# A change to a kernel

A Trainium2 kernel in raw Bass. Each change is traced through the code before it is run; then its result is given, and at the end why.

## The inputs

From the reference program:

~~~python
kernel_name = 'mk_perceiver_d1_seqx_r4_6a655e'
~~~

The reference program's inputs, by name, type and shape:

~~~text
x: float32 [32, 64, 256]
ctx_1024: float32 [32, 1601, 256]
L0_attn_Wr: float32 [256, 256]
L0_attn_Wk: float32 [256, 256]
L0_attn_Wv: float32 [256, 256]
L0_attn_Ww: float32 [256, 256]
L0_attn_Wo: float32 [256, 256]
L0_ffn_gate_w: float32 [8, 256]
L0_ffn_w1: float32 [8, 704, 256]
L0_ffn_w2: float32 [8, 256, 704]
L0_ffn_w3: float32 [8, 704, 256]
L0_ffn_sw1: float32 [704, 256]
L0_ffn_sw2: float32 [256, 704]
L0_ffn_sw3: float32 [704, 256]
~~~

## The kernel

This version passes the check below. Parts that the changes do not touch are left out, as marked.

~~~python
from contextlib import ExitStack
import numpy as np
import concourse.bass as bass
from concourse import mybir
F32 = mybir.dt.float32
F16 = mybir.dt.float16
BF16 = mybir.dt.bfloat16
I32 = mybir.dt.int32
U32 = mybir.dt.uint32
ALU = mybir.AluOpType
ACT = mybir.ActivationFunctionType
AX = mybir.AxisListType
P = 128
B, T, D = 32, 64, 256
N = 1601
KC = D // P
TILES = B * T // P
# ... lines 18 to 20 left out
GROUPS = B // GB
STEPS = T + SEGS - 1
# ... lines 23 to 28 left out
UNITS = QUARTERS * TILES
GUNITS = UNITS // GROUPS
GTILES = TILES // GROUPS
LOADS = 2 * TILES
# ... lines 33 to 37 left out
CHUNKS = B * T // CH
CTILES = CH // P
E, HID = 8, 704
HH = HID // 2
HC3 = -(-HH // P)
# ... lines 43 to 49 stand in the diff
LW = L + 1
DISTS = 4
TIE = 2.0 ** -36
PASSED = 4096.0
HALVES = 2 * CODES
CODE_SLOTS = STEPS + 1
HALF_RSQRT_MAGIC = float(0x5F3759DF - 0x00800000)
# ... lines 57 to 60 left out
FEW_ROWS = 8
# ... lines 62 to 68 left out
BACK_INCS = 1 + 3 * STEPS + (STEPS - T)
def bc(ap, n, at):
    ap = ap.unsqueeze(at)
    return ap.to_broadcast([n if k == at else s for k, s in enumerate(ap.shape)])
# ... lines 73 to 110 left out
def ctx_value(n):
    half = LOADS // GROUPS
# ... lines 113 to 156 left out
RUNS = [[("shared", t) for t in range(0, 4)], [("shared", t) for t in range(4, 8)],
        [("shared", t) for t in range(8, 12)], [("routed", t) for t in range(MOE_TILES)], [("shared", t) for t in range(12, 16)]]
FIRST = [sum(len(r) for r in RUNS[:n]) for n in range(len(RUNS))]
SHARES = [14, 15] + list(range(14))
UNIT_OF = {unit: FIRST[n] + j for n, r in enumerate(RUNS) for j, unit in enumerate(r)}
def build(nc, x, ctx_nat, ctx_tr, wr_t, wk, wv_t, ww_t, wo_t, gate_t, w1_t, w3_t, w2_t, out):
    stack = ExitStack()
    with stack:
        sem = lambda name: stack.enter_context(nc.semaphore(name))
        psum = [stack.enter_context(nc.psum_tensor(f"bank{i}", [P, 512], F32)) for i in range(8)]
# ... lines 167 to 169 left out
        returned = nc.dram_tensor("returned", (2 * B * T + 2 + MOE_TILES * P, D), F32).ap()
        cursor = [nc.sbuf_base + (-nc.sbuf_base) % 32]
        def place(name, free, dt=F32):
            size = int(np.prod(free)) * mybir.dt.size(dt)
            at = cursor[0]
            cursor[0] += size + (-size) % 32
            assert cursor[0] <= nc.sbuf_usable_end, (name, cursor[0], nc.sbuf_usable_end)
            return nc.alloc_sbuf_tensor_at(name, [P] + list(free), dt, offset=at)
        def zone(size):
            at = cursor[0]
            cursor[0] += size + (-size) % 32
            return at
        ident = place("ident", [P])
        ones = place("ones", [P])
        before = place("before", [P])
        blocks = place("blocks", [P])
        row2 = place("row2", [LW], F16)
        lane_i = place("lane_i", [1], I32)
        seg_i = place("seg_i", [1], I32)
        seg, shift_rows, tiny = place("seg", [1]), place("shift_rows", [1]), place("tiny", [1])
        magic, last, unpassed = place("magic", [1]), place("last", [1]), place("unpassed", [1])
        start = place("start", [1])
        inject_at = cursor[0]
        inject = place("inject", [STEPS])
        after = cursor[0]
        cursor[0] = inject_at
        goal = place("goal", [MOE_TILES], U32)
# ... lines 197 to 203 stand in the diff
        stats = place("stats", [4, 6])
        mv = place("mv", [CTILES, 2])
        ln_a, ln_b, ln_c, ln_d = (place(f"ln_{c}", [CTILES]) for c in "abcd")
        beyond = place("beyond", [LW])
        passed_at = cursor[0]
        passed = place("passed", [LW])
        after = cursor[0]
        cursor[0] = passed_at
        row1 = place("row1", [L])
        cursor[0] = after
        rms, rms2, rooting = place("rms", [CTILES]), place("rms2", [CTILES]), place("rooting", [1])
        lg, sc, top8 = place("lg", [CTILES, E]), place("sc", [CTILES, E]), place("top8", [CTILES, 8])
        idx, ssum, den = place("idx", [CTILES, 8], U32), place("ssum", [CTILES]), place("den", [CTILES])
        idxf = place("idxf", [CTILES, 2])
# ... lines 218 to 224 stand in the diff
        PATH = ROWS_RING * CTH * D * 4 + 3 * CTH * P * 4 + GB * T * 2 + CT * P * 2
        HALF_TILES = 2 * (2 * HH + HC3 * P) * 4
        table_at = [zone(max(TABLE, PATH + HALF_TILES)), zone(TABLE)]
        work_at = cursor[0]
        W_UP, W_DN = 2 * KC * HID * 4, 2 * HC3 * D * 4
        end_at = nc.sbuf_usable_end // 32 * 32
        kept_at = end_at - (W_UP + W_DN + 2 * KC * CH * 4)
        def at(offset):
            cursor[0] = offset
        at(lat_at)
        latT = place("latT", [KC, B * T])
# ... lines 236 to 242 left out
        lat, latn = place("lat", [TILES, D]), [place(f"latn{i}", [CTILES, D]) for i in range(2)]
        more_ctxT = [place(f"ctxT{i}", [2, KC, HC]) for i in (2, 3)]
        assert cursor[0] <= table_at[1] + TABLE
        far = place("far", [PAD])
        assert cursor[0] <= table_at[1] + TABLE
# ... lines 248 to 272 left out
        hidT = [place(f"hidT{i}", [HC3, P]) for i in range(2)]
# ... lines 274 to 276 left out
        w_r, w_v, w_w, w_o, w_ks = (place(n, [KC, D]) for n in ("w_r", "w_v", "w_w", "w_o", "w_ks"))
        w_g = place("w_g", [KC, E])
        hT = place("hT", [KC, CH])
        gate_at = cursor[0]
        gate_r, decay = place("gate_r", [CH]), place("decay", [CH])
        kv, val = place("kv", [KC, CH]), place("val", [KC, CH])
        assert cursor[0] <= kept_at, (cursor[0], kept_at)
        mix, mix2 = kv, val
        at(cursor[0] - KC * CH * 4)
        hn = place("hn", [CTILES, D])
        at(gate_at)
        w_k = place("w_k", [KC, D])
        at(kept_at)
        ws_up, ws_dn = place("ws_up", [2, KC, HID]), place("ws_dn", [2 * HC3, D])
        h2T = [place(f"h2T{i}", [KC, CH]) for i in range(2)]
        at(table_at[0])
        w_dn = place("w_dn", [E, 2 * HC3, D])
        assert cursor[0] <= table_at[0] + PATH
        at(table_at[1])
        w_up = place("w_up", [E, 2, KC, HID])
        moe_at = cursor[0]
        src = [place(f"src{i}", [D]) for i in range(3)]
        srcT = [place(f"srcT{i}", [KC, P]) for i in range(2)]
        y_sb = [place(f"y_sb{i}", [D]) for i in range(2)]
        at(table_at[1])
        back = place("back", [TILES, 2, D])
# ... lines 303 to 310 stand in the diff
        tile_of, place_of = place("tile_of", [TILES, 2], F16), place("place_of", [TILES, 2], F16)
        at_place = [place(f"at_place{i}", [CTILES, P], F16) for i in range(4)]
        in_tile = [place(f"in_tile{i}", [CTILES, MOE_TILES], F16) for i in range(4)]
        assert cursor[0] <= kept_at
        early = (align_end - table_at[1]) // W_UP
        built, set_up = sem("built"), sem("set_up")
        lat_in = [sem(f"lat_in{c}") for c in range(CHUNKS)]
        ln, ln_root = sem("ln"), sem("ln_root")
        bb_done, lat_crossed, lat_turned = sem("bb_done"), sem("lat_crossed"), sem("lat_turned")
        ctx_in = [sem(f"ctx_in{i}") for i in range(4)]
        cleared, squared, ctx_read, product = sem("cleared"), sem("squared"), sem("ctx_read"), sem("product")
        z_dve, z_act, rooted, refined = sem("z_dve"), sem("z_act"), sem("rooted"), sem("refined")
        slope_dve, slope_act, dist_done = sem("slope_dve"), sem("slope_act"), sem("dist_done")
        dist_out = [sem(f"dist_out{i}") for i in range(DISTS)]
        filled, padded, table_in = sem("filled"), sem("padded"), sem("table_in")
        step_done, stayed, gapped, barred, edged, coded, back_done, termed, spread = (
            sem(n) for n in ("step_done", "stayed", "gapped", "barred", "edged", "coded", "back_done", "termed", "spread"))
        numbered, shaped, terms_kept, terms_in = sem("numbered"), sem("shaped"), sem("terms_kept"), sem("terms_in")
        x_in = sem("x_in")
        rows_in = [sem(f"rows_in{i}") for i in range(ROWS_RING)]
        weighed, folded, masked, rows_read, added = (
            sem(n) for n in ("weighed", "folded", "masked", "rows_read", "added"))
        rec_in, shared_in, up_in, dn_in = sem("rec_in"), sem("shared_in"), sem("up_in"), sem("dn_in")
        ks_found, ks_done = sem("ks_found"), sem("ks_done")
        h_crossed, h_turned, projected, gated, decayed, valued = (
            sem(n) for n in ("h_crossed", "h_turned", "projected", "gated", "decayed", "valued"))
        scaled, kv_done, scanned, mixed, mixed2 = (sem(n) for n in ("scaled", "kv_done", "scanned", "mixed", "mixed2"))
        rms_found, rms_in, rms_root, rms_done = sem("rms_found"), sem("rms_in"), sem("rms_root"), sem("rms_done")
        attended, x_added = sem("attended"), sem("x_added")
        latents2_out = sem("latents2_out")
        h2_crossed, h2_turned, gate_found, gate_own, gate_exp, exped = (
            sem(n) for n in ("h2_crossed", "h2_turned", "gate_found", "gate_own", "gate_exp", "exped"))
        slots_built, slots_own, counted, hot, placed, order_known = (
# ... lines 344 to 349 stand in the diff
        back_in = [sem(f"back_in{c}") for c in range(CHUNKS)]
        shared_added, result = sem("shared_added"), sem("result")
        BUILT = 17
        SET_UP = 11
        TABLE_IN = 16 * sum(1 if pair == first else -(-STEPS // FEW_ROWS) for pair, first in LOADED_WITH.items())
# ... lines 355 to 357 left out
        counts, totals = psum[5][:, 0:TILES * E], psum[5][:, TILES * E:2 * TILES * E]
        places = [psum[5][:, 2 * TILES * E + k * MOE_TILES:2 * TILES * E + (k + 1) * MOE_TILES] for k in range(2)]
# ... lines 360 to 364 left out
        def shared_x(t, k):
            return h2T[t // CTILES % 2][:, k, t % CTILES * P:(t % CTILES + 1) * P]
        def gpsimd_program(e):
            heads = blocks[:, :].rearrange("p (h c) -> p h c", c=HD)
            iota = lambda tile_, pattern, first, step: e.iota(
                tile_, pattern, base=first, channel_multiplier=step, allow_small_or_imprecise_dtypes=True)
            e.memset(ident[:, :], 0.0).then_inc(built, 1)
            e.wait_ge(built, 1)
            e.affine_select(out=ident[:, :], in_=ident[:, :], compare_op=ALU.not_equal, fill=1.0, base=0,
                            pattern=[[-1, P]], channel_multiplier=1).then_inc(built, 1)
            e.iota(lane_i[:, :], [[0, 1]], base=0, channel_multiplier=1).then_inc(built, 1)
            iota(row1[:, :], [[1, L]], 1, 0).then_inc(built, 1)
            iota(inject[:, :], [[1, STEPS]], 0, 0).then_inc(built, 1)
            iota(expert_io[:, :], [[1, GB]], 0, 0).then_inc(built, 1)
# ... lines 379 to 389 left out
            e.memset(ones[:, :], 1.0).then_inc(built, 1)
# ... lines 391 to 403 left out
            e.wait_ge(bb_done, TILES)
            iota(made_low[:, :], [[2, CT * P]], 2 - MID, 0).then_inc(numbered, 1)
            e.wait_ge(lat_turned, 2 * CHUNKS)
            e.wait_ge(bb_done, TILES)
# ... lines 408 to 411 left out
            clear_table(1)
            e.wait_ge(gate_own, GATE_OWN * CHUNKS)
            iota(tile_io[:, :], [[1, MOE_TILES]], 0, 0).then_inc(slots_built, 1)
            iota(tile_no[:, :], [[1, MOE_TILES]], 0, 0).then_inc(slots_built, 1)
# ... lines 416 to 441 stand in the diff
            ln_n, gate_n, slot_n = Tally(), Tally(), Tally()
            e.wait_ge(built, BUILT)
            e.tensor_single_scalar(seg_i[:, :], lane_i[:, :], SEGS - 1, ALU.bitwise_and).then_inc(set_up, 1)
            e.wait_ge(set_up, 1)
            e.tensor_copy(seg[:, :], seg_i[:, :]).then_inc(set_up, 1)
            e.wait_ge(set_up, 2)
            e.tensor_scalar(start[:, :], seg[:, :], 0.0, BIG, ALU.is_gt, ALU.mult).then_inc(set_up, 1)
            e.tensor_scalar(shift_rows[:, :], seg[:, :], float(L), None, ALU.mult).then_inc(set_up, 1)
            e.tensor_scalar(inject[:, :], inject[:, :], seg[:, 0:1], None, ALU.subtract).then_inc(set_up, 1)
            e.tensor_scalar(last[:, :], seg[:, :], float(SEGS - 1), 4 * PASSED, ALU.is_ge, ALU.mult).then_inc(set_up, 1)
            e.wait_ge(set_up, 6)
            e.tensor_scalar(row2[:, 0:L], row1[:, :], shift_rows[:, 0:1], 2.0, ALU.add, ALU.mult).then_inc(set_up, 1)
            e.tensor_scalar(inject[:, :], inject[:, :], float(T), 2.0 * N + 1, ALU.is_ge, ALU.mult).then_inc(set_up, 1)
# ... lines 455 to 458 left out
            def layer_norm(n, from_, to):
# ... lines 460 to 475 left out
                e.tensor_tensor(ln_d[:, :], ln_b[:, :], ln_d[:, :], ALU.subtract).then_inc(ln, 1)
# ... lines 477 to 485 left out
                for t in range(CTILES):
                    e.tensor_scalar(to[:, t, :], from_[:, t, :], mv[:, t, 0:1], ln_c[:, t:t + 1],
                                    ALU.subtract, ALU.mult).then_inc(ln, 1)
# ... lines 489 to 505 left out
            def distance_refine(u):
# ... lines 507 to 509 left out
                e.tensor_tensor(zi, zi, root2[i][:, 0:nq], ALU.subtract).then_inc(refined, 1)
# ... lines 511 to 543 left out
            def code_final(g, q):
# ... lines 545 to 547 left out
                rows = code[g][:, k0:k0 + n, 0:LW]
                e.tensor_tensor(rows, stays[i][:, 0:n, :], rows, ALU.subtract).then_inc(coded, 1)
# ... lines 550 to 599 left out
            def row_features():
                n = Tally()
                e.tensor_single_scalar(lane_b[:, :], lane_i[:, :], SEGS.bit_length() - 1,
                                       ALU.logical_shift_right).then_inc(shaped, 1)
# ... lines 604 to 609 left out
                e.scalar_tensor_tensor(pick_c[:, :], pick[:, 4:5], -64.0, pick[:, 5:6], ALU.mult, ALU.subtract).then_inc(shaped, 1)
# ... lines 611 to 635 left out
            def path_features(g):
# ... lines 637 to 640 left out
                e.stream_shuffle(lim, threshold[g][:, 0:T + 1], FIRST_LANE).then_inc(termed, 1)
# ... lines 642 to 644 left out
                e.tensor_tensor(lohi, beyond[:, 0:T], beyond[:, 1:T + 1], ALU.mult).then_inc(termed, 1)
                e.tensor_scalar(sums, beyond[:, 0:T], pick[:, 0:1], pick_c[:, 0:1], ALU.mult, ALU.add).then_inc(termed, 1)
                e.wait_ge(termed, n(2))
                e.tensor_scalar(high[:, :], lohi, 1.0 / 64, None, ALU.mult).then_inc(termed, 1)
                e.scalar_tensor_tensor(sums, beyond[:, 1:T + 1], pick[:, 1:2], sums, ALU.mult, ALU.add).then_inc(termed, 1)
                e.wait_ge(termed, n(2))
                e.scalar_tensor_tensor(low, high[:, :], -64.0, lohi, ALU.mult, ALU.add).then_inc(termed, 1)
                e.scalar_tensor_tensor(sums, high[:, :], pick[:, 2:3], sums, ALU.mult, ALU.subtract).then_inc(termed, 1)
# ... lines 653 to 657 left out
                e.tensor_tensor(path_terms[:, :, :], bc(feature[:, :], GB, 1), bc(own[:, :], T, 2), ALU.mult).then_inc(spread, 1)
            def add_rows(pairs):
                for pair in pairs:
# ... lines 661 to 665 left out
                    e.tensor_tensor(xr[:, pair, :], xr[:, pair, :], psum[pair % 2][:, 0:D], ALU.add).then_inc(added, 1)
                    yield
            def recurrence(c):
# ... lines 669 to 679 left out
                for oc in range(KC):
# ... lines 681 to 685 left out
                    e.memset(decay[:, 0:CH:T], 0.0).then_inc(scaled, 1)
# ... lines 687 to 697 left out
                e.tensor_scalar(rms[:, :], psum[4][:, 0:CTILES], 1.0 / D, EPS_RMS, ALU.mult, ALU.add).then_inc(rms_in, 1)
# ... lines 699 to 717 left out
            def choose(c):
                t0 = c * CTILES
                e.wait_ge(gate_found, c + 1)
                e.tensor_copy(lg[:, :, :], psum[5][:, 0:CTILES * E].rearrange("p (t e) -> p t e", e=E)).then_inc(gate_own, 1)
                e.wait_ge(gate_own, gate_n())
                e.tensor_reduce(ssum[:, :], lg[:, :, :], AX.X, ALU.max).then_inc(gate_own, 1)
                e.wait_ge(gate_own, gate_n())
                e.tensor_tensor(lg[:, :, :], lg[:, :, :], bc(ssum[:, :], E, 2), ALU.subtract).then_inc(gate_own, 1)
# ... lines 726 to 728 left out
                e.tensor_reduce(ssum[:, :], sc[:, :, :], AX.X, ALU.add).then_inc(gate_own, 1)
# ... lines 730 to 732 left out
                e.tensor_tensor(sc[:, :, :], sc[:, :, :], bc(ssum[:, :], E, 2), ALU.mult).then_inc(gate_own, 1)
# ... lines 734 to 746 left out
                for k in range(2):
                    e.tensor_tensor(chosen[:, k, t0:t0 + CTILES, :], bc(expert_io[:, 0:E], CTILES, 1),
                                    idxf[:, :, k:k + 1].to_broadcast([P, CTILES, E]), ALU.is_equal).then_inc(gate_own, 1)
                e.wait_ge(gate_own, gate_n())
                e.tensor_tensor(weight[:, t0:t0 + CTILES, :], top8[:, :, 0:2], bc(den[:, :], 2, 2), ALU.mult).then_inc(gate_own, 1)
                gate_n(3)
                assert gate_n.n == GATE_OWN * (c + 1)
            def gate_hidden(h):
# ... lines 755 to 759 left out
                e.tensor_tensor(hid[i][:, :], psum[2 * i + 1][:, 0:HH], act_s[i][:, :], ALU.mult).then_inc(hid_done, 1)
            def turn_hidden(h):
                i, r = h % 2, HH - FULL * P
                e.wait_ge(hidT_act, h + 1)
                if h >= 2:
                    e.wait_ge(downed, h - 1)
                e.tensor_copy(hidT[i][0:r, FULL, :], psum[6][0:r, FULL * P:(FULL + 1) * P]).then_inc(hidT_dve, 1)
            def take_output(kind, t):
                n = UNIT_OF[kind, t]
                e.wait_ge(downed, 2 * n + 2)
                if kind == "shared":
                    if t >= 14:
                        e.wait_ge(shared_added, 2 * SHARES.index(t) + 2)
                    e.tensor_tensor(xr[:, t, :], xr[:, t, :], psum[7][:, 0:D], ALU.add).then_inc(y_done, 1)
                else:
# ... lines 775 to 778 left out
                    e.tensor_copy(y_sb[t % 2][:, :], psum[7][:, 0:D]).then_inc(y_done, 1)
# ... lines 780 to 795 left out
            def last_recurrence():
                c, t0 = CHUNKS - 1, TILES - CTILES
                first = [2 * UNIT_OF["shared", t] for t in range(8, 12)]
                e.wait_ge(added, TILES)
# ... lines 800 to 806 left out
                for oc in range(KC):
# ... lines 808 to 811 left out
                    e.memset(decay[:, 0:CH:T], 0.0).then_inc(scaled, 1)
# ... lines 813 to 822 left out
                e.tensor_scalar(rms[:, :], psum[6][:, 0:CTILES], 1.0 / D, EPS_RMS, ALU.mult, ALU.add).then_inc(rms_in, 1)
# ... lines 824 to 830 left out
                e.wait_ge(x_added, TILES)
# ... lines 832 to 844 left out
                for n in range(2 * CHUNKS):
# ... lines 846 to 849 left out
                    elif n == 5:
                        take_output("shared", 10)
# ... lines 852 to 856 left out
                take_output("shared", 11)
            def slots():
# ... lines 859 to 861 left out
                e.wait_ge(slots_own, slot_n())
# ... lines 863 to 865 left out
                slot_n(2)
                yield
                e.wait_ge(counted, 2)
                e.tensor_copy(tot_e[:, :, :], totals.rearrange("p (t e) -> p e t", e=E)).then_inc(slots_own, 1)
                e.wait_ge(slots_own, slot_n())
# ... lines 871 to 898 stand in the diff
                    e.tensor_tensor(prod[:, :, :], chosen[:, k, :, :], base[:, :, :], ALU.mult).then_inc(slots_own, 1)
                    e.wait_ge(slots_own, slot_n())
# ... lines 901 to 907 stand in the diff
                                       ALU.bitwise_and).then_inc(slots_own, 1)
                e.wait_ge(slots_own, slot_n(2))
                e.tensor_copy(tile_of[:, :, :], tile_of_i[:, :, :]).then_inc(slots_own, 1)
# ... lines 911 to 916 stand in the diff
                    ts = slice(c * CTILES, (c + 1) * CTILES)
                    if n >= 4:
                        e.wait_ge(placed, n - 3)
                    e.tensor_tensor(in_tile[i][:, :, :], bc(tile_no[:, :], CTILES, 1),
                                    tile_of[:, ts, k:k + 1].to_broadcast([P, CTILES, MOE_TILES]), ALU.is_equal).then_inc(hot, 1)
                    e.tensor_tensor(at_place[i][:, :, :], bc(place_no[:, :], CTILES, 1),
                                    place_of[:, ts, k:k + 1].to_broadcast([P, CTILES, P]), ALU.is_equal).then_inc(hot, 1)
                    e.wait_ge(hot, 3 * n + 1)
# ... lines 925 to 930 stand in the diff
                e.tensor_tensor(filled_by[:, :], places[0], filled_twice[:, :], ALU.add).then_inc(slots_own, 1)
                e.wait_ge(slots_own, slot_n())
                e.tensor_scalar(order[:, :], filled_by[:, :], -1.0, 0.0, ALU.add, ALU.max).then_inc(order_known, 1)
                e.scalar_tensor_tensor(filled_twice[:, :], filled_twice[:, :], 0.0, filled_by[:, :], ALU.is_gt,
                                       ALU.add).then_inc(slots_own, 1)
                e.scalar_tensor_tensor(spare_no[:, :], filled_by[:, :], 0.0, spare_no[:, :], ALU.is_equal,
                                       ALU.mult).then_inc(slots_own, 1)
                e.wait_ge(slots_own, slot_n(2))
                e.tensor_tensor(filled_by[:, :], filled_by[:, :], filled_twice[:, :], ALU.add).then_inc(slots_own, 1)
                e.wait_ge(slots_own, slot_n())
                e.tensor_tensor(goal[:, :], filled_by[:, :], spare_no[:, :], ALU.add).then_inc(order_known, 1)
            def add_shares():
                for n, t in enumerate(SHARES):
                    e.wait_ge(back_in[t // CTILES], 16)
                    e.wait_ge(y_done, UNIT_OF["shared", t if t in (12, 13) else 11] + 1)
# ... lines 946 to 962 left out
        def scalar_program(e):
# ... lines 964 to 1012 left out
            def code_bar(g, q, h):
# ... lines 1014 to 1017 left out
                if h:
                    k0, n = q * CB, code_width(q)
                    e.activation(code[g][:, k0:k0 + n, L:LW], bc(last[:, :], n, 1), ACT.Copy).then_inc(edged, 1)
# ... lines 1021 to 1049 left out
            def key_weights():
                for k in range(KC):
                    e.wait_ge(ks_found, k + 1)
                    e.activation(w_ks[:, k, :], psum[4 + k][:, 0:D], ACT.Copy).then_inc(ks_done, 1)
# ... lines 1054 to 1060 left out
            def recurrence(c):
# ... lines 1062 to 1091 left out
                for h in range(2):
                    if c >= 2:
                        e.wait_ge(upped, 4 * UNIT_OF["shared", (c - 1) * CTILES - 1] + 4)
# ... lines 1095 to 1102 left out
            def turn_source(t):
                e.wait_ge(src_crossed, t + 1)
                if t >= 2:
                    e.wait_ge(upped, 4 * UNIT_OF["routed", t - 2] + 4)
                e.activation(srcT[t % 2][:, :, :], psum[5][:, 0:D].rearrange("p (k n) -> p k n", k=KC),
                             ACT.Copy).then_inc(src_turned, 1)
            def silu_hidden(h):
# ... lines 1110 to 1113 left out
                e.activation(act_s[i][:, :], psum[2 * i][:, 0:HH], ACT.Silu).then_inc(silued, 1)
            def turn_hidden(h):
                i = h % 2
                e.wait_ge(hid_crossed, h + 1)
                if h >= 2:
                    e.wait_ge(downed, h - 1)
# ... lines 1120 to 1136 left out
            def last_recurrence():
# ... lines 1138 to 1175 left out
                for h in range(2):
                    e.wait_ge(upped, 4 * UNIT_OF["shared", 7] + 4)
# ... lines 1178 to 1202 left out
        def tensor_program(e):
# ... lines 1204 to 1213 left out
            def distance_products(u):
                n, half = divmod(u, 2)
# ... lines 1216 to 1274 left out
            def add_rows(pairs):
                for pair in pairs:
# ... lines 1277 to 1283 left out
                    for half in range(2):
                        e.wait_ge(masked, 2 * pair + half + 1)
# ... lines 1286 to 1313 left out
            def recurrence(c):
# ... lines 1315 to 1359 left out
                for t in range(CTILES):
# ... lines 1361 to 1366 left out
                    for k in range(KC):
                        last = e.matmul(psum[5 - t % 2][:, 0:D], mix[:, k, t * P:(t + 1) * P], w_o[:, k, :], start=(k == 0),
# ... lines 1369 to 1383 left out
                for t in range(CTILES):
                    for k in range(KC):
                        last = e.matmul(psum[5][:, t * E:(t + 1) * E], h2T[c % 2][:, k, t * P:(t + 1) * P], w_g[:, k, :],
                                        start=(k == 0), stop=(k == KC - 1))
                last.then_inc(gate_found, 1)
                yield
                yield
                yield
            def prepare(t):
                e.wait_ge(src_in[t % 3], 16 * (t // 3 + 1))
# ... lines 1394 to 1404 stand in the diff
                    e.wait_ge(h2_turned, 2 * (t // CTILES) + 2)
                    if h == 0:
                        e.wait_ge(shared_in, 16 * 6)
                        e.wait_ge(added, 8)
                        e.wait_ge(folded, 4 * GTILES)
                        e.wait_ge(barred, GROUPS * HALVES)
                elif half == 0:
                    e.wait_ge(src_turned, t + 1)
# ... lines 1413 to 1418 stand in the diff
                for m in range(2):
                    if h >= 2 and m == 0:
# ... lines 1421 to 1432 stand in the diff
                e.wait_ge(hid_done, h + 1)
                if h:
                    e.wait_ge(hidT_act, h)
                    e.wait_ge(hidT_dve, h)
                for c in range(HC3):
                    r = min(P, HH - c * P)
                    last = e.transpose(psum[6][0:r, c * P:(c + 1) * P], hid[i][:, c * P:c * P + r], ident[:, :])
                last.then_inc(hid_crossed, 1)
            def down(h, kind, t, half, ex):
                i = h % 2
                e.wait_ge(hidT_act, h + 1)
                e.wait_ge(hidT_dve, h + 1)
                if half == 0 and h >= 2:
# ... lines 1446 to 1457 stand in the diff
                n = 2 * len(units)
                ex = {}
                if units[0][0] == "routed":
                    ex[0] = prepare(0)
                for h in range(n + 2):
                    if h < n:
                        kind, t = units[h // 2]
                        up(h0 + h, kind, t, h % 2, ex.get(h // 2))
                    if h % 2 == 0 and h // 2 + 1 < len(units) and units[0][0] == "routed":
                        ex[h // 2 + 1] = prepare(h // 2 + 1)
                    if 0 <= h - 1 < n:
                        turn(h0 + h - 1)
                    if 0 <= h - 2 < n:
                        kind, t = units[(h - 2) // 2]
                        down(h0 + h - 2, kind, t, h % 2, ex.get((h - 2) // 2))
                    yield
            def slots():
# ... lines 1475 to 1478 left out
                e.matmul(totals, ones[:, :], flat(prod), start=True, stop=True).then_inc(counted, 1)
# ... lines 1480 to 1488 left out
            def last_recurrence():
# ... lines 1490 to 1549 left out
                e.wait_ge(x_added, TILES)
# ... lines 1551 to 1595 left out
        def sync_program(e):
            def load_ctxT(n):
                i, pair, half = ctx_slot(n), n // 2, n % 2
# ... lines 1599 to 1605 left out
            def load_rows(n):
                if n >= 2 * B:
                    return
                pair, half, b = n // 4, n // 2 % 2, n % 2
# ... lines 1610 to 1619 left out
            def load_up(tile_, n, signal):
                for m, source in enumerate((w1_t, w3_t)):
                    e.dma_start(tile_[:, m, :, :], source[n].rearrange("(k p) n -> p k n", p=P)).then_inc(signal, 16)
            def load_dn(tile_, n, signal):
                for half in range(2):
                    r0 = half * HH
                    e.dma_start(tile_[:, half * HC3:half * HC3 + FULL, :],
                                w2_t[n, r0:r0 + FULL * P, :].rearrange("(k p) n -> p k n", p=P)).then_inc(signal, 16)
                    e.dma_start(tile_[0:HH - FULL * P, half * HC3 + FULL, :],
                                w2_t[n, r0 + FULL * P:r0 + HH, :]).then_inc(signal, 16)
# ... lines 1630 to 1636 left out
            def store_distance(u):
# ... lines 1638 to 1644 left out
                for b in range(2):
                    at_lane = pair_of(pair)[b] % GB * SEGS * LANE + 2 * q * (LANE + W)
                    e.dma_start(bass.AP(spaced.tensor, at_lane, [[W, T], [LANE + W, 2], [1, W]]),
                                overlapping(dist[i][b * T:(b + 1) * T, :])).then_inc(dist_out[i], 16)
            def load_table(first, pair):
# ... lines 1650 to 1653 left out
                rows = FEW_ROWS if first < pair else STEPS
# ... lines 1655 to 1665 left out
            e.dma_start(spaced[:, T * W:LANE], far[:, :]).then_inc(padded, 16)
# ... lines 1667 to 1694 left out
            for tile_, source in ((w_k, wk), (w_r, wr_t), (w_v, wv_t), (w_w, ww_t), (w_o, wo_t), (w_g, gate_t)):
                e.dma_start(tile_[:, :, :], source.rearrange("(k p) n -> p k n", p=P)).then_inc(rec_in, 16)
            def add_rows(pairs):
                for pair in pairs:
                    yield
                    for half in range(2):
                        for b in range(2):
                            load_rows(4 * pair + 2 * half + b + ROWS_RING)
# ... lines 1703 to 1711 left out
            load_up(ws_up, E, shared_in)
            load_dn(ws_dn, E, shared_in)
# ... lines 1714 to 1717 left out
            e.wait_ge(rows_read, 2 * TILES)
            e.wait_ge(masked, 2 * TILES)
            for n in range(E):
                load_dn(w_dn[:, n], n, dn_in)
            e.wait_ge(back_done, BACK_INCS * GROUPS)
            for n in range(early):
                load_up(w_up[:, n], n, up_in)
            run(recurrence(3))
            e.wait_ge(latents2_out, 16 * CHUNKS)
# ... lines 1727 to 1732 stand in the diff
            for c in (3, 0, 1, 2):
                e.dma_start(back[:, c * CTILES:(c + 1) * CTILES, :, :],
                            returned[2 + 2 * c * CH:2 + 2 * (c + 1) * CH, :].rearrange(
                                "(n p k) d -> p n k d", p=P, k=2)).then_inc(back_in[c], 16)
            for t0, t1 in ((0, 4), (4, 8), (8, 12), (12, 14), (14, 15), (15, 16)):
                e.wait_ge(shared_added, 2 * SHARES.index(t1 - 1) + 2)
                if t1 > 14:
                    e.wait_ge(y_done, UNIT_OF["shared", t0] + 1)
# ... lines 1741 to 1747 left out
def kernel(x, ctx_1024, L0_attn_Wr, L0_attn_Wk, L0_attn_Wv, L0_attn_Ww, L0_attn_Wo, L0_ffn_gate_w,
# ... lines 1749 to 1751 left out
    experts = lambda w, s: np.concatenate([np.asarray(w), np.asarray(s)[None]], axis=0).transpose(0, 2, 1)
    arrays = dict(
        x=x, ctx_nat=ctx_1024, ctx_tr=np.asarray(ctx_1024).transpose(0, 2, 1),
        wr_t=np.asarray(L0_attn_Wr).T, wk=L0_attn_Wk, wv_t=np.asarray(L0_attn_Wv).T, ww_t=np.asarray(L0_attn_Ww).T,
        wo_t=np.asarray(L0_attn_Wo).T, gate_t=np.asarray(L0_ffn_gate_w).T,
        w1_t=experts(L0_ffn_w1, L0_ffn_sw1), w3_t=experts(L0_ffn_w3, L0_ffn_sw3), w2_t=experts(L0_ffn_w2, L0_ffn_sw2))
# ... lines 1758 to 1763 left out
~~~

## The check

Each version is built for the chip and then run in the instruction-level simulator with its race detector on. The run must end, and the outputs must be finite and agree with the reference within bounds. A version can fail by a data race, a semaphore race, a deadlock, NaN or inf, wrong values, a read of memory that it has not written, or a refusal by the build. The simulator fills memory that was never written with NaN and refuses most reads of bytes that still belong to an earlier tile. The race detector takes semaphore waits and drains, with what follows from them, as order. Queue order serves between TensorE's matmuls and transposes, except in the row-tile case below; on another engine it does not order a compute instruction's write after an earlier compute instruction's read, whatever the distance. It also counts as data races, when nothing orders them, two engines on one PSUM bank and 32-partition quadrant, reads included; two matmuls from different row tiles of one tiling mode into one bank and quadrant; and two Pool instructions in which different Q7 cores both read or both write the same 16 partitions, the cores being counted from each operand's start partition. A wait on an engine's compute instruction covers its earlier compute instructions. Most reads of SBUF or PSUM bytes last written under another tensor's name are refused, padding included.

## Change 1, to the kernel above

~~~diff
--- before.py
+++ after.py
@@ -43,7 +43,12 @@
 FULL = HH // P
 CB = 4
 CODES = -(-STEPS // CB)
-MOE_TILES = 2 * TILES + E - 1
+HALF = P // 2
+MOE_TILES = -(-(2 * B * T // HALF + E - 1) // 2)
+MIXED = E // 2
+PLAIN = MOE_TILES - MIXED
+MIXED_AT = [6, 13, 20, 27]
+TILE_AT = [PLAIN + MIXED_AT.index(n) if n in MIXED_AT else n - sum(m < n for m in MIXED_AT) for n in range(MOE_TILES)]
 EPS_LN = 1e-5
 EPS_RMS = float(np.finfo(np.float32).eps)
 MID = N + 1
@@ -197,7 +202,14 @@
         cursor[0] = after
         expert_io = place("expert_io", [GB])
         bb = place("bb", [TILES])
+        threshold_at = cursor[0]
         threshold = [place(f"threshold{g}", [SLOTS]) for g in range(GROUPS)]
+        after = cursor[0]
+        cursor[0] = threshold_at
+        tile_expert = place("tile_expert", [MOE_TILES], I32)
+        fetch_up, fetch_dn = place("fetch_up", [MIXED, KC], U32), place("fetch_dn", [MIXED, 2 * HC3], U32)
+        assert cursor[0] <= after
+        cursor[0] = after
         lane_b, pick, own = place("lane_b", [1], I32), place("pick", [SEGS]), place("own", [GB], F16)
         own_b, pick_x, pick_k, pick_c = (place(n, [1]) for n in ("own_b", "pick_x", "pick_k", "pick_c"))
         high, feature = place("high", [T], F16), place("feature", [T], F16)
@@ -218,7 +230,6 @@
         weight = place("weight", [TILES, 2])
         chosen = place("chosen", [2, TILES, E])
         slot_f, slot_i = place("slot_f", [TILES, 2]), place("slot_i", [TILES, 2], U32)
-        tile_expert = place("tile_expert", [MOE_TILES], I32)
         order = place("order", [MOE_TILES], U32)
         lat_at = zone(TILES * D * 4)
         TABLE = SLOTS * W * 4
@@ -303,8 +314,13 @@
         at(moe_at)
         tot_e, incl, base = place("tot_e", [E, TILES]), place("incl", [E, TILES]), place("base", [TILES, E])
         reset, prod = place("reset", [E, TILES]), place("prod", [TILES, E])
-        tiles_i, tiles_f, tiles_cum = place("tiles_i", [E], I32), place("tiles_f", [E]), place("tiles_cum", [E])
+        upto_half, parts_i, parts_f = place("upto_half", [E], I32), place("parts_i", [2, E], I32), place("parts_f", [2, E])
+        parts_cum, singles_from, single_end = place("parts_cum", [2, E]), place("singles_from", [1]), place("single_end", [E])
+        single_at, own_end, further = place("single_at", [E]), place("own_end", [E]), place("further", [E])
+        is_single = place("is_single", [TILES, E])
         tile_io, cmp = place("tile_io", [MOE_TILES]), place("cmp", [MOE_TILES, E])
+        half_io, half_cmp, mixed_own = place("half_io", [MIXED, 2]), place("half_cmp", [2 * MIXED, E]), place("mixed_own", [MIXED])
+        up_row, dn_row = place("up_row", [KC]), place("dn_row", [2, HC3])
         filled_by, filled_twice, spare_no = (place(n, [MOE_TILES]) for n in ("filled_by", "filled_twice", "spare_no"))
         tile_no, place_no, token_no = place("tile_no", [MOE_TILES], F16), place("place_no", [P], F16), place("token_no", [TILES], F16)
         tile_of_i, place_of_i = place("tile_of_i", [TILES, 2], I32), place("place_of_i", [TILES, 2], I32)
@@ -344,6 +360,7 @@
             sem(n) for n in ("slots_built", "slots_own", "counted", "hot", "placed", "order_known"))
         src_in = [sem(f"src_in{i}") for i in range(3)]
         src_crossed, src_turned = sem("src_crossed"), sem("src_turned")
+        second_in = sem("second_in")
         upped, silued, hid_done, hid_crossed, hidT_act, hidT_dve, downed, y_done = (
             sem(n) for n in ("upped", "silued", "hid_done", "hid_crossed", "hidT_act", "hidT_dve", "downed", "y_done"))
         y_out = [sem(f"y_out{i}") for i in range(2)]
@@ -416,26 +433,48 @@
             iota(place_no[:, :], [[1, P]], 0, 0).then_inc(slots_built, 1)
             iota(token_no[:, :], [[P, TILES]], 1, 1).then_inc(slots_built, 1)
             iota(spare_no[:, :], [[P, MOE_TILES]], 2 * B * T + 2, 1).then_inc(slots_built, 1)
+            iota(half_io[:, :, :], [[1, 2 * MIXED]], 2 * PLAIN, 0).then_inc(slots_built, 1)
+            iota(up_row[:, :], [[P, KC]], 0, 1).then_inc(slots_built, 1)
+            iota(dn_row[:, :, :], [[HH, 2], [P, HC3]], 0, 1).then_inc(slots_built, 1)
             def load_source(k):
                 e.indirect_dma_start(
                     out=src[k % 3][:, :], out_offset=None, in_=latents2[:, :],
-                    in_offset=bass.IndirectOffsetOnAxis(ap=order[:, k:k + 1], axis=0)).then_inc(src_in[k % 3], 16)
-            e.wait_ge(order_known, 3)
+                    in_offset=bass.IndirectOffsetOnAxis(ap=order[:, TILE_AT[k]:TILE_AT[k] + 1], axis=0)).then_inc(src_in[k % 3], 16)
+            e.wait_ge(order_known, 5)
             e.wait_ge(latents2_out, 16 * CHUNKS)
             for k in range(3):
                 load_source(k)
             def return_output(t):
                 e.wait_ge(y_done, UNIT_OF["routed", t] + 1)
                 if t == 0:
-                    e.wait_ge(order_known, 4)
+                    e.wait_ge(order_known, 6)
                 e.indirect_dma_start(
-                    out=returned[:, :], out_offset=bass.IndirectOffsetOnAxis(ap=goal[:, t:t + 1], axis=0),
+                    out=returned[:, :],
+                    out_offset=bass.IndirectOffsetOnAxis(ap=goal[:, TILE_AT[t]:TILE_AT[t] + 1], axis=0),
                     in_=y_sb[t % 2][:, :], in_offset=None).then_inc(y_out[t % 2], 16)
+            def fetch(j, out, source, rows):
+                e.indirect_dma_start(out=out, out_offset=None, in_=source.rearrange("e r n -> (e r) n"),
+                                     in_offset=bass.IndirectOffsetOnAxis(ap=rows, axis=0)).then_inc(second_in, 16)
+            def fetch_second_up(j):
+                before_it = UNIT_OF["routed", MIXED_AT[j - 1]] if j else UNIT_OF["shared", 11]
+                e.wait_ge(downed, 2 * before_it + 2)
+                e.wait_ge(order_known, 6)
+                for m, source in enumerate((w1_t, w3_t)):
+                    for k in range(KC):
+                        fetch(j, ws_up[:, m, k, :], source, fetch_up[:, j, k:k + 1])
+            def fetch_second_dn(j):
+                for c in range(2 * HC3):
+                    fetch(j, ws_dn[:, c, :], w2_t, fetch_dn[:, j, c:c + 1])
+            fetched_from = [3] + [n + 5 for n in MIXED_AT[:-1]]
             for k in range(3, MOE_TILES):
                 e.wait_ge(src_crossed, k - 2)
                 load_source(k)
                 if k >= 4:
                     return_output(k - 4)
+                if k in fetched_from:
+                    fetch_second_up(fetched_from.index(k))
+                if k - 1 in fetched_from:
+                    fetch_second_dn(fetched_from.index(k - 1))
             for t in range(MOE_TILES - 4, MOE_TILES):
                 return_output(t)
         def vector_program(e):
@@ -871,28 +910,39 @@
                 e.tensor_tensor_scan(incl[:, :, :].rearrange("p e t -> p (e t)"), reset[:, :, :].rearrange("p e t -> p (e t)"),
                                      tot_e[:, :, :].rearrange("p e t -> p (e t)"), 0.0, ALU.mult, ALU.add).then_inc(slots_own, 1)
                 e.wait_ge(slots_own, slot_n())
-                e.tensor_scalar(tiles_i[:, :], incl[:, :, TILES - 1], float(P - 1), None, ALU.add).then_inc(slots_own, 1)
-                e.wait_ge(slots_own, slot_n())
-                e.tensor_single_scalar(tiles_i[:, :], tiles_i[:, :], 7, ALU.logical_shift_right).then_inc(slots_own, 1)
-                e.wait_ge(slots_own, slot_n())
-                e.tensor_copy(tiles_f[:, :], tiles_i[:, :]).then_inc(slots_own, 1)
-                e.wait_ge(slots_own, slot_n())
-                e.tensor_tensor_scan(tiles_cum[:, :], ones[:, 0:E], tiles_f[:, :], 0.0, ALU.mult, ALU.add).then_inc(slots_own, 1)
-                e.wait_ge(slots_own, slot_n())
-                e.wait_ge(slots_built, 5)
-                e.tensor_tensor(cmp[:, :, :], bc(tile_io[:, :], E, 2), bc(tiles_cum[:, :], MOE_TILES, 1),
-                                ALU.is_ge).then_inc(slots_own, 1)
-                e.wait_ge(slots_own, slot_n())
-                e.tensor_reduce(tile_io[:, :], cmp[:, :, :], AX.X, ALU.add).then_inc(slots_own, 1)
-                e.wait_ge(slots_own, slot_n())
-                e.tensor_scalar(tile_expert[:, :], tile_io[:, :], float(E - 1), None, ALU.min).then_inc(order_known, 1)
-                e.tensor_tensor(tiles_f[:, :], tiles_cum[:, :], tiles_f[:, :], ALU.subtract).then_inc(slots_own, 1)
-                e.tensor_tensor(incl[:, :, :], incl[:, :, :], tot_e[:, :, :], ALU.subtract).then_inc(slots_own, 1)
+                e.tensor_scalar(upto_half[:, :], incl[:, :, TILES - 1], float(HALF - 1), None, ALU.add).then_inc(slots_own, 1)
+                e.tensor_tensor(tot_e[:, :, :], incl[:, :, :], tot_e[:, :, :], ALU.subtract).then_inc(slots_own, 1)
                 e.wait_ge(slots_own, slot_n(2))
                 e.tensor_tensor(base[:, :, :], counts.rearrange("p (t e) -> p t e", e=E),
-                                incl[:, :, :].rearrange("p e t -> p t e"), ALU.add).then_inc(slots_own, 1)
+                                tot_e[:, :, :].rearrange("p e t -> p t e"), ALU.add).then_inc(slots_own, 1)
+                e.tensor_single_scalar(parts_i[:, 0, :], upto_half[:, :], 7, ALU.logical_shift_right).then_inc(slots_own, 1)
+                e.tensor_scalar(parts_i[:, 1, :], upto_half[:, :], 6, 1, ALU.logical_shift_right,
+                                ALU.bitwise_and).then_inc(slots_own, 1)
+                e.wait_ge(slots_own, slot_n(3))
+                e.tensor_copy(parts_f[:, :, :], parts_i[:, :, :]).then_inc(slots_own, 1)
                 e.wait_ge(slots_own, slot_n())
-                e.scalar_tensor_tensor(base[:, :, :], bc(tiles_f[:, :], TILES, 1), float(P), base[:, :, :], ALU.mult,
+                for n in range(2):
+                    e.tensor_tensor_scan(parts_cum[:, n, :], ones[:, 0:E], parts_f[:, n, :], 0.0, ALU.mult,
+                                         ALU.add).then_inc(slots_own, 1)
+                e.tensor_scalar(own_end[:, :], parts_f[:, 0, :], float(P), None, ALU.mult).then_inc(slots_own, 1)
+                e.wait_ge(slots_own, slot_n(3))
+                e.tensor_scalar(singles_from[:, :], parts_cum[:, 0, E - 1:E], 2.0, 2.0 * PLAIN, ALU.mult,
+                                ALU.max).then_inc(slots_own, 1)
+                e.tensor_tensor(is_single[:, :, :], base[:, :, :], bc(own_end[:, :], TILES, 1), ALU.is_ge).then_inc(slots_own, 1)
+                e.wait_ge(slots_own, slot_n(2))
+                e.tensor_scalar(single_end[:, :], parts_cum[:, 1, :], singles_from[:, 0:1], None, ALU.add).then_inc(slots_own, 1)
+                e.wait_ge(slots_own, slot_n())
+                e.tensor_tensor(single_at[:, :], single_end[:, :], parts_f[:, 1, :], ALU.subtract).then_inc(slots_own, 1)
+                e.tensor_tensor(parts_f[:, 0, :], parts_cum[:, 0, :], parts_f[:, 0, :], ALU.subtract).then_inc(slots_own, 1)
+                e.wait_ge(slots_own, slot_n(2))
+                e.scalar_tensor_tensor(further[:, :], parts_cum[:, 0, :], -2.0, single_at[:, :], ALU.mult,
+                                       ALU.add).then_inc(slots_own, 1)
+                e.scalar_tensor_tensor(base[:, :, :], bc(parts_f[:, 0, :], TILES, 1), float(P), base[:, :, :], ALU.mult,
+                                       ALU.add).then_inc(slots_own, 1)
+                e.wait_ge(slots_own, slot_n(2))
+                e.tensor_tensor(is_single[:, :, :], is_single[:, :, :], bc(further[:, :], TILES, 1), ALU.mult).then_inc(slots_own, 1)
+                e.wait_ge(slots_own, slot_n())
+                e.scalar_tensor_tensor(base[:, :, :], is_single[:, :, :], float(HALF), base[:, :, :], ALU.mult,
                                        ALU.add).then_inc(slots_own, 1)
                 e.wait_ge(slots_own, slot_n())
                 for k in range(2):
@@ -901,7 +951,7 @@
                     e.tensor_reduce(slot_f[:, :, k], prod[:, :, :], AX.X, ALU.add).then_inc(slots_own, 1)
                     e.wait_ge(slots_own, slot_n())
                 e.tensor_copy(slot_i[:, :, :], slot_f[:, :, :]).then_inc(order_known, 1)
-                e.wait_ge(order_known, 2)
+                e.wait_ge(order_known, 1)
                 e.tensor_single_scalar(tile_of_i[:, :, :], slot_i[:, :, :].bitcast(I32), 7,
                                        ALU.logical_shift_right).then_inc(slots_own, 1)
                 e.tensor_single_scalar(place_of_i[:, :, :], slot_i[:, :, :].bitcast(I32), P - 1,
@@ -911,6 +961,7 @@
                 e.tensor_copy(place_of[:, :, :], place_of_i[:, :, :]).then_inc(slots_own, 1)
                 e.wait_ge(slots_own, slot_n(2))
                 e.wait_ge(latents2_out, 16 * CHUNKS)
+                e.wait_ge(slots_built, 8)
                 yield
                 for n in range(2 * CHUNKS):
                     k, c, i = n // CHUNKS, n % CHUNKS, n % 4
@@ -925,6 +976,29 @@
                     e.tensor_tensor(in_tile[i][:, :, :], in_tile[i][:, :, :], bc(token_no[:, ts], MOE_TILES, 2),
                                     ALU.mult).then_inc(hot, 1)
                     yield
+                e.tensor_tensor(cmp[:, :, :], bc(tile_io[:, :], E, 2), bc(parts_cum[:, 0, :], MOE_TILES, 1),
+                                ALU.is_ge).then_inc(slots_own, 1)
+                e.tensor_tensor(half_cmp[:, :, :], bc(half_io[:, :, :].rearrange("p j b -> p (j b)"), E, 2),
+                                bc(single_end[:, :], 2 * MIXED, 1), ALU.is_ge).then_inc(slots_own, 1)
+                e.wait_ge(slots_own, slot_n(2))
+                e.tensor_reduce(tile_io[:, :], cmp[:, :, :], AX.X, ALU.add).then_inc(slots_own, 1)
+                e.tensor_reduce(half_io[:, :, :].rearrange("p j b -> p (j b)"), half_cmp[:, :, :], AX.X,
+                                ALU.add).then_inc(slots_own, 1)
+                e.wait_ge(slots_own, slot_n(2))
+                e.scalar_tensor_tensor(mixed_own[:, :], tile_io[:, PLAIN:MOE_TILES], float(E), tile_io[:, PLAIN:MOE_TILES],
+                                       ALU.is_lt, ALU.mult).then_inc(slots_own, 1)
+                e.wait_ge(slots_own, slot_n())
+                e.tensor_tensor(half_io[:, :, :], half_io[:, :, :], bc(mixed_own[:, :], 2, 2), ALU.add).then_inc(slots_own, 1)
+                e.wait_ge(slots_own, slot_n())
+                e.tensor_scalar(half_io[:, :, :], half_io[:, :, :], float(E - 1), None, ALU.min).then_inc(slots_own, 1)
+                e.tensor_scalar(tile_expert[:, 0:PLAIN], tile_io[:, 0:PLAIN], float(E - 1), None, ALU.min).then_inc(slots_own, 1)
+                e.wait_ge(slots_own, slot_n(2))
+                e.tensor_copy(tile_expert[:, PLAIN:MOE_TILES], half_io[:, :, 0]).then_inc(order_known, 1)
+                e.scalar_tensor_tensor(fetch_up[:, :, :], bc(half_io[:, :, 1], KC, 2), float(D), bc(up_row[:, :], MIXED, 1),
+                                       ALU.mult, ALU.add).then_inc(order_known, 1)
+                e.scalar_tensor_tensor(fetch_dn[:, :, :], bc(half_io[:, :, 1], 2 * HC3, 2), float(HID),
+                                       bc(dn_row[:, :, :].rearrange("p s c -> p (s c)"), MIXED, 1), ALU.mult,
+                                       ALU.add).then_inc(order_known, 1)
                 e.wait_ge(placed, 2 * CHUNKS)
                 e.tensor_copy(filled_twice[:, :], places[1]).then_inc(slots_own, 1)
                 e.wait_ge(slots_own, slot_n())
@@ -1394,11 +1468,11 @@
                 if t:
                     e.wait_ge(src_turned, t)
                 else:
-                    e.wait_ge(order_known, 3)
+                    e.wait_ge(order_known, 5)
                 for k in range(KC):
                     last = e.transpose(psum[5][:, k * P:(k + 1) * P], src[t % 3][:, k * P:(k + 1) * P], ident[:, :])
                 last.then_inc(src_crossed, 1)
-                return e.value_load(tile_expert[0:1, t:t + 1], min_val=0, max_val=E - 1)
+                return e.value_load(tile_expert[0:1, TILE_AT[t]:TILE_AT[t] + 1], min_val=0, max_val=E - 1)
             def up(h, kind, t, half, ex):
                 i = h % 2
                 if kind == "shared":
@@ -1413,6 +1487,10 @@
                     if t == 0:
                         e.wait_ge(up_in, 32 * E)
                         e.wait_ge(dn_in, 64 * E)
+                    elif t in MIXED_AT:
+                        e.wait_ge(second_in, 16 * (2 * KC + 2 * HC3) * (MIXED_AT.index(t) + 1))
+                if kind == "shared" and t == 12 and half == 0:
+                    e.wait_ge(shared_in, 2 * 16 * 6)
                 if kind == "shared" and t == 8 and half == 0:
                     e.wait_ge(added, TILES)
                     e.wait_ge(folded, 4 * TILES)
@@ -1421,12 +1499,19 @@
                         e.wait_ge(silued, h - 1)
                     elif h >= 2:
                         e.wait_ge(hid_done, h - 1)
+                    columns = slice(half * HH, (half + 1) * HH)
                     for k in range(KC):
                         if kind == "shared":
-                            lhsT, rhs = shared_x(t, k), ws_up[:, m, k, half * HH:(half + 1) * HH]
+                            last = e.matmul(psum[2 * i + m][:, 0:HH], shared_x(t, k), ws_up[:, m, k, columns], start=(k == 0),
+                                            stop=(k == KC - 1))
+                        elif t in MIXED_AT:
+                            e.matmul(psum[2 * i + m][0:HALF, 0:HH], srcT[t % 2][:, k, 0:HALF],
+                                     w_up[:, bass.ds(ex, 1), m, k, columns], start=(k == 0), stop=(k == KC - 1))
+                            last = e.matmul(psum[2 * i + m][HALF:P, 0:HH], srcT[t % 2][:, k, HALF:P], ws_up[:, m, k, columns],
+                                            start=(k == 0), stop=(k == KC - 1))
                         else:
-                            lhsT, rhs = srcT[t % 2][:, k, :], w_up[:, bass.ds(ex, 1), m, k, half * HH:(half + 1) * HH]
-                        last = e.matmul(psum[2 * i + m][:, 0:HH], lhsT, rhs, start=(k == 0), stop=(k == KC - 1))
+                            last = e.matmul(psum[2 * i + m][:, 0:HH], srcT[t % 2][:, k, :],
+                                            w_up[:, bass.ds(ex, 1), m, k, columns], start=(k == 0), stop=(k == KC - 1))
                     last.then_inc(upped, 1)
             def turn(h):
                 i = h % 2
@@ -1446,12 +1531,18 @@
                     e.wait_ge(y_done, h // 2)
                 for c in range(HC3):
                     r = min(P, HH - c * P)
+                    first_c, last_c = half == 0 and c == 0, half == 1 and c == HC3 - 1
                     if kind == "shared":
-                        rhs = ws_dn[0:r, half * HC3 + c, :]
+                        last = e.matmul(psum[7][:, 0:D], hidT[i][0:r, c, :], ws_dn[0:r, half * HC3 + c, :], start=first_c,
+                                        stop=last_c)
+                    elif t in MIXED_AT:
+                        e.matmul(psum[7][0:HALF, 0:D], hidT[i][0:r, c, 0:HALF], w_dn[0:r, bass.ds(ex, 1), half * HC3 + c, :],
+                                 start=first_c, stop=last_c)
+                        last = e.matmul(psum[7][HALF:P, 0:D], hidT[i][0:r, c, HALF:P], ws_dn[0:r, half * HC3 + c, :],
+                                        start=first_c, stop=last_c)
                     else:
-                        rhs = w_dn[0:r, bass.ds(ex, 1), half * HC3 + c, :]
-                    last = e.matmul(psum[7][:, 0:D], hidT[i][0:r, c, :], rhs, start=(half == 0 and c == 0),
-                                    stop=(half == 1 and c == HC3 - 1))
+                        last = e.matmul(psum[7][:, 0:D], hidT[i][0:r, c, :], w_dn[0:r, bass.ds(ex, 1), half * HC3 + c, :],
+                                        start=first_c, stop=last_c)
                 last.then_inc(downed, 1)
             def experts(units):
                 h0 = 2 * UNIT_OF[units[0]]
@@ -1727,6 +1818,9 @@
             e.wait_ge(gate_own, GATE_OWN * CHUNKS)
             for n in range(early, E):
                 load_up(w_up[:, n], n, up_in)
+            e.wait_ge(downed, 2 * UNIT_OF["routed", MIXED_AT[-1]] + 2)
+            load_up(ws_up, E, shared_in)
+            load_dn(ws_dn, E, shared_in)
             e.wait_ge(downed, 2 * UNIT_OF["routed", MOE_TILES - 1] + 2)
             for i in range(2):
                 e.wait_ge(y_out[i], 16 * ((MOE_TILES + 1 - i) // 2))
~~~

### Trace

1. Hunk inventory, in order.
- Constants: HALF=64, MOE_TILES 39 to 36, MIXED=4, PLAIN=32, MIXED_AT, TILE_AT.
- `threshold` bytes get an overlay: `tile_expert`, `fetch_up`, `fetch_dn`. The old `tile_expert` place goes.
- The `moe_at` scratch gains `upto_half` to `dn_row`.
- New semaphore `second_in`.
- Pool: three iotas (`slots_built` to 8), TILE_AT indices, indirect fetches into `ws_up`/`ws_dn`, `order_known` waits 5 and 6.
- Vector `slots`: new slot arithmetic; expert tables computed after the hot loop.
- Tensor: wait 5, mixed branches in `up` and `down` on banks 0-3 and 7, a second `shared_in` wait.
- Sync: shared weights reloaded.

2. Capacity. 2*2048/64 = 64, plus 7 is 71 halves, so 36 tiles. With F full tiles and S singles, 2F+S <= 71. `singles_from` = max(2F, 64). F=32 gives singles 64..70 at most; F=35 gives 70 and S<=1; F<32 gives 64..71. All are below 72.

3. Slot values. A count remainder of 64 gives 127: >>7 is 0, bit 6 is 1, one single. Remainder 65 gives 128: one full tile, no single. For a single row with base = 128*full + r, adding 128*(cum-full) and then 64*(single_at - 2cum) leaves 64*single_at + r, with r<64. The formula is right. `tot_e` now holds the exclusive prefix and `base` reads it after `slot_n(2)`.

4. Tally counts in the first part: 2, 3, 1, 3, 2, 1, 2, 2, 1, 1 instructions, matching the `slot_n` arguments. `parts_f[:, 0, :]` is overwritten only after `own_end` and the scans were waited for. `further` and `base` in one pair touch different bytes. After the loop: 2, 2, 1, 1, 2, again matching.

5. Expert lookup. For a single's half index i, the count of `single_end` <= i names its expert, leading empty experts included. When F>32, a full tile at n>=32 has both halves below `singles_from`, so the count is 0 and `mixed_own` supplies the expert. Otherwise `tile_io` is 8 and `is_lt` makes it 0. The clamp to 7 covers empty halves.

6. `order_known`: slot_i 1, tile_expert 2, fetch_up 3, fetch_dn 4, order 5, goal 6. The waits say 1, 5 and 6, so each meets its producer. TILE_AT is used for `order`, `goal` and `value_load` alike: trip 6 uses column 32, trip 7 uses column 6, trip 35 uses column 31.

7. Fetch rows. `fetch_up` = e*256 + 128k + p, within 9*256. `fetch_dn` = e*704 + 352s + 128c + p. For s=1, c=2, p=127 that is e*704+735, which for e=7 is 5663 < 6336, so in bounds. Partitions 96..127 of that block take foreign rows, but `down` reads only `0:r` with r=96. Index tiles are U32 and [P,1] per fetch. The rearranged iota operands have matching element counts: `half_io` is [P,4,2] against `[[1, 8]]`; the Trainium skill does not say how the builder treats this.

8. Can the fetch overwrite live weights? `fetch_second_up(0)` waits `downed` for shared 11, whose `down` is the last reader. Later j wait `downed` for the preceding mixed unit, and `fetch_second_dn` comes after that wait on the same queue. Each j adds 10 increments of 16, so 160, 320, 480, 640 match `16 * (2 * KC + 2 * HC3) * (index + 1)`. No j+1 fetch starts before j's tile was consumed, so the shared semaphore cannot be filled early.

9. Deadlock? `fetched_from` = [3, 11, 18, 25]. At k=3 Pool waits for shared 11, which precedes `prepare(0)` on the queue of TensorE. The down fetch at k=4 follows `return_output(0)`, done around pipeline trip 3, while mixed tile 6 starts at trip 12. For j=1, k=12 needs `src_crossed` 10 and output 8, trips 16 and 19, while tile 13 starts at trip 26. For j=3, k=26 needs output 22, trip 47, and tile 27 starts at 54. Sources 3 ahead are already queued. No cycle.

10. Reload. Sync waits `downed` for routed 27, then adds 96 to `shared_in`; shared 12 waits 192 = `2 * 16 * 6`. The earlier wait for 96 lies long before those increments. Sync's waits in front of the reload depend on nothing from shared 12 on, so the reload is reached.

11. Mixed matmuls. Outputs [0:64] and [64:128] are quadrants 0-1 and 2-3 of one bank; both operands start at partition 0, so only the column tile differs. The Trainium skill says `first_mm` clears bits only in the quadrants written, so two open groups in bank 0 do not clear each other. `then_inc` sits on the last matmul, and matmuls complete in program order. K=96 in `down` starts at row 0 as well, so no second row tile arises.

12. Scratch overlay. `src`, `srcT`, `y_sb` occupy moe_at+0..7168. `half_io` lies at 4768, `up_row` 5088, `dn_row` 5120, `filled_by` 5152..5312. Everything below 5152 is last read before `order_known` 5, which gates `load_source` and hence `srcT`. `filled_by`, `filled_twice` and `spare_no` lie in `y_sb[0]`, written by `take_output` after `downed`. The routed `hid_done` that this follows is a later Vector increment than goal, which orders it.

13. Does the scratch meet `hn`? Old scratch ended at 10688; new ends at 11648, and `assert cursor[0] <= kept_at` guards it. Iotas and `tile_of`/`place_of`, written ahead of the `latents2_out` wait, now reach 6400 rather than 5312. Whether `hn`, perhaps the store's source, lies there depends on lines 248 to 276, left out. This stays open.

14. `threshold` overlay: 160+32+96 = 288 bytes against two `threshold` tiles of at least 65 floats each. Readers printed are `path_features` on Vector, long waited through `termed`; slots follow all chunks' gates.

15. No fault is shown in the printed lines. The riskiest access is the Pool fetch into `ws_up`, closed by `e.wait_ge(downed, 2 * before_it + 2)` and, for the reader, the `second_in` wait. The residual risk is an unseen alias of the enlarged scratch, which would appear as a data race. The forecast is a pass.

Verdict before the run: it passes the check (chance of passing: 73 in 100).

### Result

The version passed the check. It also gave the right result on a Trainium2 chip.

## Why change 1 passed

A near version failed with a data race:

~~~text
RaceCondition: Single-core race (core 0)
WRITE(incl_186) without proper synchronization with prior op READ(incl_186) which is DVE instruction #1824, but this WRITE is only synchronized with DVE instructions through #1823.
Prior Instruction I-3952 : DVE TensorScalarPtr wait:S[slots_own]>=5 out=[dt.int32@upto_half_190_set:[[8, 128], [1, 8]]] in=[dt.float32@incl_186_set+15:[[128, 128], [16, 8]], 63] op0=AluOpType.add reverse0=False op1=AluOpType.bypass reverse1=False apply_transpose=False is_tensor_scalar_addr=False is_scalar_tensor_tensor=False is_tensor_tensor_scan=False negate_second_output=False  update:S[slots_own]++1
[cut]
~~~

From that version to this one:

~~~diff
--- before.py
+++ after.py
@@ -912,8 +912,8 @@
                 e.wait_ge(slots_own, slot_n())
                 e.tensor_scalar(upto_half[:, :], incl[:, :, TILES - 1], float(HALF - 1), None, ALU.add).then_inc(slots_own, 1)
-                e.tensor_tensor(incl[:, :, :], incl[:, :, :], tot_e[:, :, :], ALU.subtract).then_inc(slots_own, 1)
+                e.tensor_tensor(tot_e[:, :, :], incl[:, :, :], tot_e[:, :, :], ALU.subtract).then_inc(slots_own, 1)
                 e.wait_ge(slots_own, slot_n(2))
                 e.tensor_tensor(base[:, :, :], counts.rearrange("p (t e) -> p t e", e=E),
-                                incl[:, :, :].rearrange("p e t -> p t e"), ALU.add).then_inc(slots_own, 1)
+                                tot_e[:, :, :].rearrange("p e t -> p t e"), ALU.add).then_inc(slots_own, 1)
                 e.tensor_single_scalar(parts_i[:, 0, :], upto_half[:, :], 7, ALU.logical_shift_right).then_inc(slots_own, 1)
                 e.tensor_scalar(parts_i[:, 1, :], upto_half[:, :], 6, 1, ALU.logical_shift_right,
~~~

The tightest place is the pair on the Vector engine after the scan. `e.tensor_scalar(upto_half[:, :], incl[:, :, TILES - 1], ...)` reads `incl`, and the subtraction follows with no wait between them.

The near version wrote that subtraction back into `incl`. Its message names the pair: the prior reader is I-3952, whose output is `upto_half` and whose input is `incl_186_set+15`, DVE #1824. The write to `incl_186` was synchronized only through #1823. The rule comes from the check's description and the message: queue order on this engine does not order a write after an earlier read.

Here the line is `e.tensor_tensor(tot_e[:, :, :], incl[:, :, :], tot_e[:, :, :], ALU.subtract)`. Both neighbours now only read `incl`. The last earlier reader of `tot_e`, the scan, is covered by the `e.wait_ge(slots_own, slot_n())` in front of the pair. `base` reads `tot_e` after `slot_n(2)`.

In the kernel before the change, the in-place write to `incl` stood after several such waits, so its reader `tiles_i` had long finished. The passing version ran right on the chip; the near version on a chip is not run.

The trace in hindsight. The pass was reached, but the deciding hazard was not examined. Step 3 followed `tot_e` only as far as its read by `base`, and step 4 checked overwriting only for `parts_f` and for the pair of `further` and `base`; neither asked what the subtraction may overwrite beside the `upto_half` read of `incl`. The recounted 36 tiles, 160 per fetch, 192, 288 bytes, 6400 and 11648 all agree. Step 13's doubt about `hn` is settled by the run. Step 14's "two `threshold` tiles" rested on left-out `GB` and `SLOTS`, and steps 9, 12 and 14 assumed orders partly left out. Steps 8, 10 and 11 close the weight refetch, the reload and the split matmuls by printed lines.

To carry over. When Vector instructions are regrouped under fewer waits, check each output, in-place ones included, against what the instructions since the last wait read: under this check, queue order does not protect an earlier read.
